# A change to a kernel

A Trainium2 kernel in raw Bass. Each change is traced through the code before it is run; then its result is given, and at the end why.

## The inputs

The reference program's inputs, by name, type and shape:

~~~text
x: float32 [16, 112, 256]
ctx_1024: float32 [16, 375, 256]
g_xattn: float32 [2]
g_ffn: float32 [2]
L0_xattn_ln_gamma: float32 [256]
L0_xattn_ln_beta: float32 [256]
L0_xattn_w_q: float32 [256, 1024]
L0_xattn_w_kv: float32 [256, 2048]
L0_xattn_w_out: float32 [1024, 256]
L0_xattn_b_out: float32 [256]
L0_xattn_gate: float32 [1]
L0_ffn_w_freq_real: float32 [256, 256]
L0_ffn_w_freq_imag: float32 [256, 256]
L0_ffn_bias: float32 [256]
L1_xattn_Wq: float32 [256, 256]
L1_xattn_bq: float32 [256]
L1_xattn_Wk: float32 [256, 256]
L1_xattn_bk: float32 [256]
L1_xattn_Wv: float32 [256, 256]
L1_xattn_bv: float32 [256]
L1_ffn_scale: float32 [256]
L1_ffn_gate_w: float32 [16, 256]
L1_ffn_gate_b: float32 [16]
L1_ffn_mlp1_w: float32 [16, 512, 256]
L1_ffn_mlp1_b: float32 [16, 512]
L1_ffn_mlp2_w: float32 [16, 256, 256]
L1_ffn_mlp2_b: float32 [16, 256]
~~~

## The kernel

This version passes the check below. Parts that the changes do not touch are left out, as marked.

~~~python
from contextlib import ExitStack
import numpy as np
import concourse.bass as bass
from concourse import mybir
F32 = mybir.dt.float32
F32R = mybir.dt.float32r
I32 = mybir.dt.int32
ALU = mybir.AluOpType
ACT = mybir.ActivationFunctionType
AX = mybir.AxisListType
B, TQ, D = 16, 112, 256
SK = 375
KT = D // 128
NH, DH = 16, 64
NP = NH // 2
INNER = NH * DH
KEYT, NKEY = 125, 3
SKE = SK + 1
NE, TOPK = 16, 4
# ... lines 20 to 32 left out
AB_WIDTH = 40
# ... lines 34 to 37 left out
XB, YB = 6, 10
# ... lines 39 to 51 left out
class Event:
    def __init__(self, handle, per, unit=1):
        self.handle, self.per, self.unit = handle, per, unit
    def wait_ge(self, eng, step, k, shift=0):
        n = step.off + shift
        fixed = (self.per * n + k) * self.unit
        if step.reg is None:
            if fixed > 0:
                eng.wait_ge(self.handle, fixed)
        else:
            eng.wait_ge(self.handle, step.reg * (self.per * self.unit) + fixed)
    def done(self, ins):
        ins.then_inc(self.handle, self.unit)
class Step:
    def __init__(self, reg, off, par, heads=True, tail=True, load=True):
        self.reg, self.off, self.par = reg, off, par
        self.heads, self.tail, self.load = heads, tail, load
# ... lines 69 to 74 left out
class Chain:
    def __init__(self, eng, semaphore):
        self.eng, self.semaphore, self.n = eng, semaphore, 0
    def __call__(self, ins):
        ins.then_inc(self.semaphore, 1)
        self.n += 1
    def wait_ge(self):
        self.eng.wait_ge(self.semaphore, self.n)
class Count:
    def __init__(self, handle):
        self.handle = handle
    def wait_ge(self, eng, n):
        if n > 0:
            eng.wait_ge(self.handle, n)
    def done(self, ins):
        ins.then_inc(self.handle, 1)
PERIOD = 2 * NP
BATCH = [Step(None, b, b % 2) for b in range(B)]
def due(slot, at):
    b, rest = divmod(slot - at, PERIOD)
    return BATCH[b] if rest == 0 and 0 <= b < B else None
# ... lines 96 to 100 left out
def build(nc, x, ctx, g_xattn, g_ffn, ln_gamma, ln_beta, w_q, w_kv, w_out, b_out, gate, w_re, w_im,
# ... lines 102 to 104 left out
    with top:
        def sb(name, shape, dt=F32, scope=top):
            return scope.enter_context(nc.sbuf_tensor(name, shape, dt))
        def sem(name):
            return top.enter_context(nc.semaphore(name))
        def event(name, per, unit=1):
            return Event(sem(name), per, unit)
        ident = sb("ident", [128, 128])
        earlier = sb("earlier", [128, NE, NE])
# ... lines 114 to 138 left out
        base = nc.dram_tensor("base", (B * TQ, D), F32).ap()
# ... lines 140 to 142 left out
        def load_expert(eng, n):
            (room, slot), e = ROOMS[n], TURN[n]
            at = room[:, slot * 1024:(slot + 1) * 1024]
# ... lines 146 to 157 left out
        def turn_half(eng, n, half, bank):
            room, slot = ROOMS[n]
            at = room[:, slot * 1024 + half * 512:slot * 1024 + (half + 1) * 512]
# ... lines 161 to 176 left out
        def weights_turned(eng, n):
            for half in range(2):
                c_wlo.wait_ge(eng, 2 * S_USE[n] + half - 1)
                c_wt.done(turn_half(eng, n, half, WB[half]))
        def weights_high(eng, n):
            for half in range(2):
                c_wt.wait_ge(eng, 2 * S_USE[n] + half + 1)
                c_whi.done(eng.activation(split_place(n, half, 0), WB[half][:, :], ACT.Copy))
        def weights_low(eng, n):
            for half in range(2):
                c_whi.wait_ge(eng, 2 * S_USE[n] + half + 1)
                c_wlo.done(eng.tensor_tensor(split_place(n, half, 1), WB[half][:, :],
                                             split_place(n, half, 0).bitcast(F32), ALU.subtract))
        program(nc, sb, event, sem, banks, ident, k_low, qx_lo, zeros, earlier, ones, seen, sel, tile_f, wkv, stage_w, tile_bufs,
# ... lines 191 to 194 left out
def program(nc, sb, event, sem, banks, ident, k_low, qx_lo, zeros, earlier, ones, seen, sel, tile_f, wkv, stage_w, tile_bufs,
            b1_r, w_e, zb, c_wt, c_wlo, turn_half, split_place, weights_turned, weights_high, weights_low, load_expert, base, entries,
# ... lines 197 to 200 left out
    with scope:
        def t(name, shape, dt=F32):
            return sb(name, shape, dt, scope)
        wkv_hi, wkv_lo = wkv
        wq = t("wq", [128, KT, INNER])
# ... lines 206 to 210 left out
        ctxT_lo[0] = t("ctxT_lo0", [128, KT, SKE], F32R)
        for n in (1, 2):
# ... lines 213 to 223 stand in the diff
        oT = t("oT", [128, NP, TQ])
        ctxT_hi[1] = t("ctxT_hi1", [128, KT, SKE], F32R)
        ctxT_lo[1] = t("ctxT_lo1", [128, KT, SKE], F32R)
        ctx_in[0] = t("ctx_in0", [128, NKEY, D])
# ... lines 228 to 235 left out
        negmax = t("negmax", [TQ, NH])
        rowsum = t("rowsum", [TQ, NH])
        rinv = t("rinv", [TQ, NH])
        ln_h = t("ln_h", [TQ, 12])
        xb0 = t("xb0", [128, D])
        qk_hi = t("qk_hi", [128, KT, TQ], F32R)
# ... lines 242 to 254 stand in the diff
        GAMMA, BETA, BQ, BK, RMS = range(5)
        row_rms = t("row_rms", [128, D])
        gbrow = t("gbrow", [128, NE])
        gt = t("gt", [128, 7])
        consts = t("consts", [128, 3])
        before = t("before", [TQ, TQ], F32R)
# ... lines 261 to 267 stand in the diff
        cmp_a = t("cmp_a", [TQ, NE, NE])
        cmp_b = t("cmp_b", [TQ, NE, NE])
# ... lines 270 to 278 left out
        at = t("at", [TQ, TOPK], I32)
        row = t("row", [TQ, D])
# ... lines 281 to 287 stand in the diff
        first, sums, plan = t("first", [TQ, NE]), t("sums", [TQ, 4]), t("plan", [TQ, 2])
        need = cmp_b
        onehot = t("onehot", [TQ, 2, NE])
        first_i, first_p_i = t("first_i", [TQ, 1], I32), t("first_p_i", [TQ, 1], I32)
# ... lines 292 to 297 stand in the diff
        KV = [ps_kv[:, n, :] for n in range(2)]
        OT = ps_ot[:, 0, :]
        TL = ps_ot[:, 1, :]
# ... lines 301 to 304 left out
        T, H, Y = S, PT, OT
# ... lines 306 to 311 left out
        s_b2 = sem("s_b2")
# ... lines 313 to 318 left out
        s_wkv_lo = [sem(f"s_wkv_lo{n}") for n in range(4)]
        s_su_pe = sem("s_su_pe")
# ... lines 321 to 327 stand in the diff
        f_z = [sem(f"f_z{n}") for n in range(YB)]
        f_zb = [sem(f"f_zb{n}") for n in range(B)]
# ... lines 330 to 336 left out
        e_x = event("e_x", 1, 16)
        e_ctx = event("e_ctx", 1, 16)
        kv_pe, kv_act, kv_dve = sem("kv_pe"), sem("kv_act"), sem("kv_dve")
        e_mv_h = event("e_mv_h", 1)
        e_rs_h = event("e_rs_h", 1)
        e_xn = event("e_xn", 1)
        f_q, f_k = sem("f_q"), [sem(f"f_k{n}") for n in range(2)]
        e_s = event("e_s", NP)
        e_max = event("e_max", NP)
        e_exp = event("e_exp", NH)
        e_rinv = event("e_rinv", NP)
        e_prob = event("e_prob", NP)
        e_pt_pe = event("e_pt_pe", NP)
# ... lines 350 to 355 stand in the diff
        e_tl_act = event("e_tl_act", 7)
        e_tl_dve = event("e_tl_dve", 6)
        e_mv_t = event("e_mv_t", 3)
        e_rs_t = event("e_rs_t", 3)
        e_n = event("e_n", 3)
        e_n3 = event("e_n3", 1)
        e_xb = event("e_xb", 3)
        e_bias1 = event("e_bias1", 1)
        e_gmax = event("e_gmax", 1)
        e_gexp = event("e_gexp", 1)
        e_route = event("e_route", 1)
        e_pool = event("e_pool", 1)
        e_mask = event("e_mask", 1)
        e_seen = event("e_seen", 1)
        e_sent = event("e_sent", 1)
        e_at = event("e_at", 1)
        scale_h = float(DH) ** -0.5
        scale_1 = float(D) ** -0.5
        PASSES = ((0, 0), (0, 1), (1, 0))
        HI_HI, HI_LO, LO_HI = (slice(at, at + NE) for at in (0, 32, 64))
# ... lines 376 to 383 stand in the diff
        KV_AT = (("v", 1, 0), ("x", 0, -5), ("k", 2, 1), ("q", 0, -3), ("r", 0, 36), ("k", 7, 10),
                 ("v", 3, 6), ("q", 1, 3), ("v", 4, 9), ("c", 0, -5), ("c", 1, -4), ("k", 5, 7),
                 ("k", 0, -3), ("v", 2, 2), ("e", 0, 39), ("k", 4, 5), ("v", 5, 10), ("k", 6, 9),
                 ("k", 3, 3), ("k", 1, -1), ("v", 0, -1))
        KV_ONCE = [("w", 2 * n + half, B - 1, at) for n, at in ON_KV.items() for half in range(2)]
# ... lines 389 to 394 left out
        AT_T0A = 19
        FIRST, LAST = AT_LN, PERIOD * (B - 1) + 56
# ... lines 397 to 403 stand in the diff
            own += [(BATCH[b], kind, n) for kind, n, b, at in KV_ONCE if PERIOD * b + at == slot]
            return [use for use in own if use[0]]
        AT_PLAN = {PLANNED[0]: tuple(range(41, 51)), PLANNED[1]: (40, 41, 41, 42, 42, 43, 43, 44, 44, 45)}
        AT_LIST_P, AT_LIST = 46, {PLANNED[0]: 52, PLANNED[1]: 47}
        KV_ORDER = [(kind, n, step.off) for slot in range(FIRST, LAST) for step, kind, n in kv_groups(slot)]
        KV_USE = {use: i for i, use in enumerate(KV_ORDER)}
        KV_HI, KV_LO, ONLY_DVE = [0], [0], "enpol"
        for kind, n, b in KV_ORDER:
            KV_HI.append(KV_HI[-1] + int(kind not in ONLY_DVE))
            KV_LO.append(KV_LO[-1] + int(kind != "x"))
        Q_MOVES, K_MOVES = 2 * 16, 2 * 16
        def queries(b, half):
            return Q_MOVES * (2 * b + half)
        def keys(b, p):
            return K_MOVES * ((NP * b + p) // 2)
        def use_of(step, kind, n):
            return KV_USE[kind, n, step.off]
# ... lines 421 to 427 left out
        ST_WK, ST_RE, ST_IM, ST_COS, ST_SIN, ST_NSIN, ST_A, ST_B = range(0, 8 * KT, KT)
# ... lines 429 to 440 left out
        def wait_turned(eng, n):
            if n in ON_S:
                c_wt.wait_ge(eng, 2 * S_USE[n] + 2)
            else:
                eng.wait_ge(kv_pe, use_of(BATCH[B - 1], "w", 2 * n + 1) + 1)
# ... lines 446 to 463 left out
        def _(eng):
# ... lines 465 to 475 left out
            def store_base(b):
                eng.wait_ge(kv_dve, KV_LO[use_of(BATCH[b], "e", 0) + 1])
                eng.dma_start(base[b * TQ:(b + 1) * TQ, :], base_row[:, :]).then_inc(f_base, 16)
# ... lines 479 to 495 left out
            def move(step, kind, n):
# ... lines 497 to 504 left out
                if kind == "k":
                    eng.wait_ge(kv_dve, KV_LO[use_of(step, kind, n) + 1])
# ... lines 507 to 510 left out
            STAGED = {4: (ST_WK, Wk1, ld_stage), 5: (ST_A, Wq1, ld_stage), 8: (ST_RE, w_re, ld_dft),
                      9: (ST_COS, dft[0], ld_dft), 10: (ST_IM, w_im, ld_dft), 11: (ST_SIN, dft[1], ld_dft),
                      12: (ST_NSIN, dft[2], ld_dft)}
            for g in range(FIRST, LAST_BODY + 13):
# ... lines 515 to 517 left out
                if g == -7:
                    e_xn.wait_ge(eng, BATCH[0], 1)
# ... lines 520 to 523 left out
                if g in STAGED:
                    at, w, sem_ = STAGED[g]
                    load(stage[:, at:at + KT, :], wide(w), sem_)
                if 13 <= g < 17:
                    rows_ = slice((g - 13) * 256, (g - 12) * 256)
# ... lines 529 to 546 left out
                if nx and nx.off >= 2:
                    e_xn.wait_ge(eng, BATCH[nx.off - 1], 1)
                    e_xb0.wait_ge(eng, BATCH[nx.off - 2], 1)
                    load_x(nx.off)
                nx = due(g, -16)
                if nx and nx.off >= 2:
                    eng.wait_ge(kv_pe, use_of(BATCH[nx.off - 1], "c", 0) + 1)
                    if nx.off >= 3:
                        e_tl.wait_ge(eng, BATCH[nx.off - 3], 8)
# ... lines 556 to 568 left out
            eng.wait_ge(kv_pe, max(use_of(BATCH[B - 1], "k", NP - 1), use_of(BATCH[B - 1], "v", 5)) + 1)
# ... lines 570 to 573 left out
            for k in range(TILES):
# ... lines 575 to 578 left out
                if k in (0, N_A):
                    eng.wait_ge(kv_dve, OWNED[plan_of(k)])
# ... lines 581 to 586 left out
                if k in PAD_AT:
                    eng.wait_ge(s_pad, 1)
                    eng.wait_ge(s_blank, 1)
# ... lines 590 to 594 left out
            eng.wait_ge(f_base, 16 * B)
            eng.dma_start(base_sb[0:TQ, :, :], base.rearrange("(b t) d -> t b d", t=TQ)).then_inc(f_base_in, 16)
# ... lines 597 to 611 left out
            for n in range(YB):
                eng.wait_ge(f_z[n], 16 * len(range(n, TILES, YB)))
            eng.wait_ge(f_out, 16 * B)
        @block.gpsimd
        def _(eng):
# ... lines 617 to 628 left out
            eng.affine_select(out=ident[:, :], in_=ident[:, :], compare_op=ALU.not_equal, fill=1.0,
                              base=0, pattern=[[-1, 128]], channel_multiplier=1).then_inc(s_ident, 1)
            def constants():
# ... lines 632 to 639 left out
                for c in range(TOPK):
                    eng.memset(choice[:, c:c + 1], float(c))
                eng.iota(region_i[:, :], pattern=[[REGION, NE]], base=0, channel_multiplier=0)
                eng.iota(small_i[:, 0:NE], pattern=[[TILE, NE]], base=TILE, channel_multiplier=0)
                eng.iota(small_i[:, NE:2 * NE], pattern=[[REGION // TILE, NE]], base=0, channel_multiplier=0)
                eng.iota(small_i[:, 2 * NE:2 * NE + 1], pattern=[[0, 1]], base=0, channel_multiplier=1
                         ).then_inc(s_zero, 1)
                eng.wait_ge(s_zero, 2)
                eng.tensor_copy(region[:, :], region_i[:, :])
# ... lines 649 to 657 stand in the diff
                                  base=0, pattern=[[1, NE], [-1, NE]], channel_multiplier=0).then_inc(s_zero, 1)
            def tail(g):
                tb = due(g, 21)
                if tb:
                    e_xb.done(eng.tensor_tensor(xb1[:, :], x1[:, :], rows[0:TQ, 1, :], ALU.add))
                tb = due(g, 22)
                if tb:
                    e_mv_t.wait_ge(eng, tb, 2)
                    e_rs_t.done(eng.tensor_tensor(ln_t[:, 9:10], ln_t[:, 8:9], consts[0:TQ, 0:1], ALU.pow))
                tb = due(g, 32)
# ... lines 668 to 674 stand in the diff
                    e_xb.done(eng.tensor_tensor(xm[:, :], xm[:, :], x3[:, :], ALU.add))
            def tail_end(g):
                tb = due(g, 19)
# ... lines 678 to 684 left out
                if tb:
                    e_mv_t.wait_ge(eng, tb, 3)
                    e_rs_t.done(eng.tensor_tensor(ln_t[:, 10:12], ln_t[:, 8:10],
                                                  consts[0:TQ, 0:1].broadcast_to([TQ, 2]), ALU.pow))
                tb = due(g, 34)
                if tb:
# ... lines 691 to 693 left out
                    e_n.wait_ge(eng, tb, 3)
                    for c in range(TOPK):
                        eng.tensor_scalar(entry[:, c, PLACE:PLACE + 1], tile_f[0:TQ, :], float(TOPK),
                                          float(tb.off * TQ * TOPK + c), ALU.mult, ALU.add)
                    e_sent.done(eng.tensor_tensor(row[:, :], tn[:, :], row_rms[0:TQ, :], ALU.mult))
                tb = due(g, 38)
                if tb:
                    eng.wait_ge(kv_dve, KV_LO[use_of(tb, "r", 0) + 1])
                    e_seen.done(eng.tensor_tensor(seen[:, :], seen[:, :].bitcast(F32), mask[:, :].bitcast(F32), ALU.add))
                for c in range(TOPK):
                    tb = due(g, AT_SEND[c])
                    if tb:
# ... lines 706 to 709 left out
                        eng.indirect_dma_start(
                            entries.rearrange("n (t k) -> (n t) k", k=2),
                            bass.IndirectOffsetOnAxis(at[:, c:c + 1], 0), entry[:, c, :], None
                            ).then_inc(f_sent, 16)
# ... lines 714 to 719 stand in the diff
                if g == AT_ZEROS:
                    eng.memset(zeros, 0.0).then_inc(s_fill, 1)
                if g == AT_FILL:
                    eng.wait_ge(s_su, len(SETUP))
                    eng.memset(filler[:, :, :], 0.0)
                    eng.iota(filler_i[:, :], pattern=[[1, 2 * TILE]], base=PLACES, channel_multiplier=2 * TILE
# ... lines 726 to 728 left out
            def tile(k):
                j = k - 6
                if 0 <= j < TILES:
                    n = ORDER[j]
                    eng.wait_ge(kv_dve, listed_by(j))
                    c_yb.wait_ge(eng, j + 1)
                    eng.indirect_dma_start(places[:, :], bass.IndirectOffsetOnAxis(place_i[:, n:n + 1], 0),
                                           ysb[:, j % YB, :], None).then_inc(f_z[j % YB], 16)
            def lists(g):
                if g == PERIOD * PLANNED[1] + AT_LIST_P:
                    eng.wait_ge(s_plan, 2)
                    eng.wait_ge(kv_pe, use_of(BATCH[PLANNED[0]], "l", 0) + 1)
                    eng.wait_ge(f_sent, 16 * TOPK * B)
# ... lines 742 to 757 left out
            for g in range(FIRST, LAST):
# ... lines 759 to 761 left out
                nx = due(g, AT_LN)
                if nx:
                    e_mv_h.wait_ge(eng, nx, 1)
                    e_rs_h.done(eng.tensor_tensor(ln_h[:, 9:10], ln_h[:, 8:9], consts[0:TQ, 0:1], ALU.pow))
# ... lines 766 to 771 stand in the diff
                        e_rinv.wait_ge(eng, st, p + 1)
                        e_prob.done(eng.tensor_tensor(
                            prob[0:TQ, p % 2, :, :], prob[0:TQ, p % 2, :, :],
                            rinv[:, 2 * p:2 * p + 2].unsqueeze(2).broadcast_to([TQ, 2, SK]), ALU.mult))
# ... lines 776 to 807 left out
        def _(eng):
# ... lines 809 to 814 left out
            def split(n):
                eng.wait_ge(ld_wkv[n], 16)
                eng.activation(w_kv_part(wkv_hi, n), w_kv_part(w_kv_in, n), ACT.Copy).then_inc(s_wkv, 1)
            def projection(step, kind, n):
# ... lines 819 to 823 left out
                if kind == "x":
                    for k in range(KT):
                        ins = eng.activation(xnT[:, k, :], bank[:, k * TQ:(k + 1) * TQ], ACT.Identity,
                                             bias=cols[:, BETA, k:k + 1], scale=cols[:, GAMMA, k:k + 1])
                if kind == "r":
                    eng.activation(rT[HI_HI, :], bank[0:NE, 0:TQ], ACT.Copy)
                    ins = eng.activation(rT[HI_LO, :], bank[0:NE, 0:TQ], ACT.Copy)
                if kind == "w":
                    if n == 2 * 1:
                        e_xb0.wait_ge(eng, BATCH[B - 1], 1)
                    ins = eng.activation(split_place(n // 2, n % 2, 0), bank[:, :], ACT.Copy)
                if kind == "c":
                    ins = eng.activation(ctxT_hi[step.par][:, n, 0:SK], bank[:, 0:SK], ACT.Copy)
                if kind == "q":
                    for head in range(2):
                        own = slice(64 * head, 64 * head + 64)
                        ins = eng.activation(
                            qx_hi[own, head, n * NP // 2:(n + 1) * NP // 2, :].rearrange("p a t -> p (a t)"),
                            bank[own, 0:NP // 2 * TQ], ACT.Copy, scale=scale_h)
                if kind == "k":
# ... lines 844 to 851 stand in the diff
                e_pt_pe.wait_ge(eng, st, p - 1)
                for half in range(2):
                    h = 2 * p + half
                    e_exp.done(eng.activation(prob[0:TQ, p % 2, half, :], S[0:TQ, half, 0:SK], ACT.Exp,
                                              bias=negmax[:, h:h + 1], accum_out=rowsum[:, h:h + 1]))
            def normed(tb, n):
                e_tl.wait_ge(eng, tb, n + 1)
                e_tl_act.done(eng.activation(nT[:, :, :].rearrange("p k t -> p (k t)"),
                                             TL[:, 0:KT * TQ], ACT.Copy, scale=-0.5))
            def tail(g):
                tb = due(g, 22)
# ... lines 863 to 902 left out
            def tile(k):
# ... lines 904 to 912 left out
                if 0 <= j < TILES:
                    n = ORDER[j]
                    eng.wait_ge(kv_dve, listed_by(j))
                    c_y.wait_ge(eng, j + 1)
                    if j >= YB:
                        eng.wait_ge(f_z[j % YB], 16 * (j // YB))
                    c_yb.done(eng.activation(ysb[:, j % YB, :], Y[:, 0:D], ACT.Copy,
                                             scale=weight[:, n:n + 1]))
            for g in range(FIRST, LAST):
# ... lines 922 to 929 left out
                if g == 20:
                    eng.wait_ge(ld_b1, 32)
# ... lines 932 to 946 stand in the diff
                    for step, kind, n in kv_groups(g):
                        projection(step, kind, n)
                    for p in range(NP):
                        st = due(g, AT_S[p])
                        if st:
                            exponents(st, p)
                    for p in range(NP):
                        st = due(g, AT_PT[p])
                        if st:
                            e_pt_pe.wait_ge(eng, st, p + 1)
                            e_o.wait_ge(eng, st, p)
                            e_pt_hi.done(eng.activation(
                                pT_hi[:, :, :, :].rearrange("p h k t -> p h (k t)"),
                                PT[0:KEYT, :, 0:NKEY * TQ], ACT.Copy))
                    tail_end(g)
                else:
                    for p in range(NP):
# ... lines 964 to 974 stand in the diff
                        if st:
                            exponents(st, p)
                    for p in range(NP):
                        st = due(g, AT_PT[p])
                        if st:
                            e_pt_pe.wait_ge(eng, st, p + 1)
                            e_o.wait_ge(eng, st, p)
                            e_pt_hi.done(eng.activation(
                                pT_hi[:, :, :, :].rearrange("p h k t -> p h (k t)"),
                                PT[0:KEYT, :, 0:NKEY * TQ], ACT.Copy))
                    for k in SLOT_TILES.get(g - LAST_BODY, ())[:1]:
# ... lines 986 to 989 left out
                if g - LAST_BODY in S_AT:
# ... lines 991 to 999 left out
        def _(eng):
            ch, ct = Chain(eng, s_ch), Chain(eng, s_ct)
            eng.memset(qx_lo[64:128, :, :, :].bitcast(F32), 0.0).then_inc(s_low, 1)
            def setup(n):
                eng.wait_ge(s_su_pe, n + 1)
                at = {0: ST_WK, 1: ST_A, 4: ST_A, 5: ST_B}.get(n)
                if n in (0, 1):
                    ins = eng.tensor_copy(stage[:, at:at + KT, :].rearrange("p k n -> p (k n)"), TL[:, :])
                if n == 2:
                    eng.tensor_copy(nT[:, :, :], cols[:, BQ, :].unsqueeze(2).broadcast_to([128, KT, TQ]))
                    ins = eng.tensor_scalar(wqk[:, :, :].rearrange("p k n -> p (k n)"), TL[:, :],
                                            scale_1, None, ALU.mult)
                if n == 3:
                    eng.tensor_scalar(qbk[:, :], TL[:, 0:KT], scale_1, None, ALU.mult)
                    eng.tensor_copy(kbq[:, :], TL[:, KT:2 * KT])
                    for m in range(HT):
                        half = slice(m * 128, (m + 1) * 128)
# ... lines 1017 to 1021 left out
                    ins = eng.tensor_copy(gwT[:, :, :].rearrange("p k n -> p (k n)"),
                                          TL[:, AT_GW:AT_GW + KT * NE])
                if n in (4, 5):
                    ins = eng.tensor_scalar(stage[:, at:at + KT, :].rearrange("p k n -> p (k n)"),
                                            TL[:, :], 1.0 / D, None, ALU.mult)
                if n == 6:
                    ins = eng.tensor_copy(fmix[:, :, :].rearrange("p k n -> p (k n)"), TL[:, :])
                ins.then_inc(s_su, 1)
            def projection(step, kind, n):
# ... lines 1031 to 1037 left out
                if kind == "r":
                    eng.tensor_tensor(rT[LO_HI, :], bank[0:NE, 0:TQ], rT[HI_HI, :].bitcast(F32), ALU.subtract)
                    ins = eng.tensor_tensor(pos[:, :], bank[0:TQ, 256:256 + NE], region[:, :], ALU.add)
                if kind == "n":
                    ins = eng.tensor_copy(n_e[:, :], bank[0:TQ, 0:NE])
                if kind == "o":
                    which = PLANNED.index(step.off)
                    own = slice((TILE_A, TILE_B)[which], (TILE_B, TILE_P)[which])
# ... lines 1046 to 1048 left out
                    ins = eng.tensor_copy(owner_i[:, 2 * which * AB_WIDTH:2 * (which + 1) * AB_WIDTH],
                                          bank[0:1, 0:2 * AB_WIDTH])
                if kind == "l":
                    which = PLANNED.index(step.off)
                    own = slice((TILE_A, TILE_B)[which], (TILE_B, TILE_P)[which])
                    wide = (N_A, N_B)[which]
                    eng.tensor_copy(place_i[:, own], bank[:, 0:wide])
                    ins = eng.tensor_copy(weight[:, own], bank[:, wide:2 * wide])
                if kind == "p":
                    eng.tensor_copy(place_i[:, TILE_P:TILES], bank[:, PLACE * N_P:(PLACE + 1) * N_P])
# ... lines 1059 to 1066 stand in the diff
                                            split_place(n // 2, n % 2, 0).bitcast(F32), ALU.subtract)
                if kind == "c":
                    ins = eng.tensor_tensor(ctxT_lo[step.par][:, n, 0:SK], bank[:, 0:SK],
                                            ctxT_hi[step.par][:, n, 0:SK].bitcast(F32), ALU.subtract)
                if kind == "q":
                    for head in range(2):
                        own = slice(64 * head, 64 * head + 64)
                        pairs = slice(n * NP // 2, (n + 1) * NP // 2)
                        ins = eng.scalar_tensor_tensor(
# ... lines 1076 to 1078 left out
                            ALU.subtract)
                if kind == "k":
                    if keys(step.off, n):
                        eng.wait_ge(f_k[n % 2], keys(step.off, n))
# ... lines 1083 to 1091 stand in the diff
                chain.wait_ge()
                chain(eng.bn_aggr(at[:, 6:8], at[:, 0:6]))
                chain.wait_ge()
# ... lines 1095 to 1099 left out
            def ahead(g):
                nx = due(g, AT_LN)
# ... lines 1102 to 1106 left out
                nx = due(g, AT_XN)
# ... lines 1108 to 1149 left out
            def tail(g):
# ... lines 1151 to 1176 left out
                if tb:
# ... lines 1178 to 1180 left out
                    eng.wait_ge(kv_dve, KV_LO[use_of(tb, "r", 0) + 1])
# ... lines 1182 to 1256 left out
            def make_plan(tb, n):
                early = tb.off == PLANNED[0]
                if n == 0:
                    wide_sum(full[:, :], over(n_e[:, :]), along(steps[:, :]), ALU.is_ge)
                    if not early:
                        ct(eng.tensor_tensor(todo[:, :], n_e[:, :], region[:, :], ALU.add))
                        ct.wait_ge()
                        eng.tensor_copy(pad_i[:, :], todo[:, :]).then_inc(s_pad, 1)
# ... lines 1265 to 1267 left out
                if n == 1 and not early:
                    eng.wait_ge(s_pad, 1)
# ... lines 1270 to 1277 left out
                    eng.tensor_copy(first_p_i[:, :], sums[:, 0:1]).then_inc(s_plan, 1)
# ... lines 1279 to 1301 left out
                if n == 7:
                    ct(eng.tensor_scalar(plan[:, 0:1], sums[:, 1:2], NE - 1.0, None, ALU.min))
                    ct(eng.tensor_scalar(sums[:, 2:3], sums[:, 1:2], NE - 0.5, NONE - float(SURE[1] - N_A),
                                         ALU.is_ge, ALU.mult))
                    ct.wait_ge()
                    ct(eng.scalar_tensor_tensor(sums[:, 3:4], sums[:, 0:1], tile_f[0:TQ, :], sums[:, 2:3], ALU.add,
                                                ALU.add))
                    ct.wait_ge()
                if n == 8:
                    ct(eng.tensor_scalar(plan[:, 1:2], sums[:, 3:4], float(NONE), float(TILE), ALU.min, ALU.mult))
                    ct.wait_ge()
                    eng.tensor_copy(first_i[:, :], sums[:, 3:4]).then_inc(s_plan, 1)
                if n == 9 and early:
                    ct(eng.tensor_scalar(take[:, :], span[:, 0, :], -1.0, float(N_A), ALU.mult, ALU.add))
                    ct.wait_ge()
                    ct(eng.scalar_tensor_tensor(take[:, :], take[:, :], 0.0, full[:, :], ALU.max, ALU.min))
                    ct.wait_ge()
                if n == 9 and not early:
# ... lines 1320 to 1329 stand in the diff
                x, s, own = turns(k)
                if x or s:
                    c_hi.wait_ge(eng, k + 1)
                    c_lo.done(eng.tensor_tensor(tT_lo[:, k % 2, own], T[:, k % 2, own],
                                                tT_hi[:, k % 2, own].bitcast(F32), ALU.subtract))
# ... lines 1335 to 1344 left out
            for g in range(FIRST, LAST):
# ... lines 1346 to 1363 left out
                if g == AT_B2:
                    eng.wait_ge(ld_w, 16 * N_W)
                    eng.wait_ge(s_zero, 3)
                    ch(eng.tensor_copy(b2[HI_HI, :], base_row[0:NE, :]))
                    eng.tensor_copy(b2[LO_HI, :], base_row[0:NE, :])
                    ch.wait_ge()
                    eng.tensor_tensor(b2[HI_LO, :], base_row[0:NE, :], b2[HI_HI, :].bitcast(F32), ALU.subtract
                                      ).then_inc(s_b2, 1)
                tail_first(g)
                for p in range(NP):
                    st = due(g, AT_S[p])
                    if st:
                        e_s.wait_ge(eng, st, p + 1)
                        e_max.done(eng.tensor_reduce(negmax[:, 2 * p:2 * p + 2], S[0:TQ, :, 0:SK], AX.X,
                                                     ALU.max, negate=True))
                for p in range(NP):
                    st = due(g, AT_S[p] + 1)
                    if st:
                        e_exp.wait_ge(eng, st, 2 * p + 2)
# ... lines 1383 to 1388 stand in the diff
                        e_pt_hi.wait_ge(eng, st, p + 1)
                        e_pt_lo.done(eng.tensor_tensor(
                            pT_lo[:, :, :, :].rearrange("p h k t -> p h (k t)"),
                            PT[0:KEYT, :, 0:NKEY * TQ],
                            pT_hi[:, :, :, :].bitcast(F32).rearrange("p h k t -> p h (k t)"),
                            ALU.subtract))
                for step, kind, n in kv_groups(g):
                    projection(step, kind, n)
                for k in SLOT_TILES.get(g - LAST_BODY, ())[:1]:
# ... lines 1398 to 1401 left out
                if g - LAST_BODY in S_AT:
                    weights_low(eng, S_AT[g - LAST_BODY])
                for tb in (BATCH[b] for b in PLANNED):
# ... lines 1405 to 1421 left out
        def _(eng):
# ... lines 1423 to 1475 left out
            def projection(step, kind, n):
# ... lines 1477 to 1484 left out
                if kind == "e":
                    eng.wait_ge(kv_dve, KV_LO[use_of(step, "r", 0) + 1])
                    if step is ZERO:
                        eng.wait_ge(s_b2, 1)
# ... lines 1489 to 1492 left out
                if kind == "k" and n == 0:
                    eng.wait_ge(kv_dve, KV_LO[use_of(step, "c", 1) + 1])
# ... lines 1495 to 1499 left out
                if kind == "v" and n % NKEY == 0 and step is ZERO:
                    eng.wait_ge(s_wkv_lo[2 + n // NKEY], 1)
                if use >= 2:
                    if KV_ORDER[use - 2][0] not in ONLY_DVE:
                        eng.wait_ge(kv_act, KV_HI[use - 1])
                    if KV_ORDER[use - 2][0] != "x":
                        eng.wait_ge(kv_dve, KV_LO[use - 1])
# ... lines 1507 to 1561 left out
                if kind == "v":
                    j, half = n % NKEY, n // NKEY
# ... lines 1564 to 1568 left out
            def out_projection(tb, pairs):
                e_oT.wait_ge(eng, tb, pairs[-1] + 1)
# ... lines 1571 to 1574 left out
            def tail(tb, n):
# ... lines 1576 to 1584 left out
                if n in (1, 3, 9):
                    e_n.wait_ge(eng, tb, {1: 1, 3: 2, 9: 3}[n])
# ... lines 1587 to 1629 left out
            def load_experts(k):
                n = FULL_AT[k] - plan_of(k) * N_A
                if n % GROUP == 0:
                    which = plan_of(k)
                    if n == 0:
                        eng.wait_ge(kv_dve, OWNED[which])
# ... lines 1636 to 1642 left out
            def tile(k):
                x, s, own = turns(k)
                if k == 0:
                    c_wlo.wait_ge(eng, 2 * len(ON_S))
                    eng.wait_ge(kv_dve, KV_LO[use_of(BATCH[B - 1], "w", 2 * max(ON_KV) + 1) + 1])
# ... lines 1648 to 1692 left out
            for g in range(FIRST, LAST):
# ... lines 1694 to 1696 left out
                for p in range(NP):
                    st = due(g, AT_S[p])
                    if st:
                        eng.wait_ge(f_q, queries(st.off, p // 4) + Q_MOVES)
                        if p % 4 == 0:
                            eng.wait_ge(kv_dve, KV_LO[use_of(st, "q", p // 4) + 1])
# ... lines 1703 to 1728 left out
                for n, at, last_at in T_LATE:
                    tb = also(g, at, last_at)
                    if tb:
                        tail(tb, n)
                tb = due(g, AT_T0A)
# ... lines 1734 to 1738 left out
                for p in range(NP):
                    st = due(g, AT_O[p])
                    if st:
# ... lines 1742 to 1756 stand in the diff
                        e_exp.wait_ge(eng, BATCH[B - 1], NH)
                    weights_turned(eng, S_AT[g - LAST_BODY])
                for k in SLOT_TILES.get(g - LAST_BODY, ())[1:]:
# ... lines 1760 to 1762 left out
            eng.wait_ge(kv_dve, KV_LO[len(KV_ORDER)])
# ... lines 1764 to 1795 left out
~~~

## The check

Each version is built for the chip and then run in the instruction-level simulator with its race detector on. The run must end, and the outputs must be finite and agree with the reference within bounds. A version can fail by a data race, a semaphore race, a deadlock, NaN or inf, wrong values, a read of memory that it has not written, or a refusal by the build. The simulator fills memory that was never written with NaN and refuses most reads of bytes that still belong to an earlier tile. The race detector takes semaphore waits and drains, with what follows from them, as order. Queue order serves between TensorE's matmuls and transposes, except in the row-tile case below; on another engine it does not order a compute instruction's write after an earlier compute instruction's read, whatever the distance. It also counts as data races, when nothing orders them, two engines on one PSUM bank and 32-partition quadrant, reads included; two matmuls from different row tiles of one tiling mode into one bank and quadrant; and two Pool instructions in which different Q7 cores both read or both write the same 16 partitions, the cores being counted from each operand's start partition. A wait on an engine's compute instruction covers its earlier compute instructions. Most reads of SBUF or PSUM bytes last written under another tensor's name are refused, padding included.

## Change 1, to the kernel above

~~~diff
--- before.py
+++ after.py
@@ -213,11 +213,10 @@
             ctx_in[n] = t(f"ctx_in{n}", [128, NKEY, D])
         kx = t("kx", [128, NP, 2, SKE], F32R)
         qx_hi = t("qx_hi", [128, 2, NP, TQ], F32R)
-        v_hi = t("v_hi", [128, NKEY, INNER], F32R)
-        v_lo = t("v_lo", [128, NKEY, INNER], F32R)
+        vx = t("vx", [128, NKEY, NH, 2, DH], F32R)
         prob = t("prob", [128, 2, 2, SK])
-        pT_hi = t("pT_hi", [KEYT, 2, NKEY, TQ], F32R)
-        pT_lo = t("pT_lo", [KEYT, 2, NKEY, TQ], F32R)
+        pTx = t("pTx", [KEYT, 2, 2, NKEY, TQ], F32R)
+        pT_hi, pT_lo = (pTx[:, n, :, :, :] for n in range(2))
         wo = t("wo", [128, NP, D])
         with ExitStack() as place:
             base_sb = sb("base_sb", [128, B, D], F32, place)
@@ -242,13 +241,14 @@
         qk_lo = t("qk_lo", [128, KT, TQ], F32R)
         prob1 = t("prob1", [TQ, SK])
         prob1T = t("prob1T", [KEYT, NKEY, TQ])
+        numbers = prob1T[0:TQ, :, :].rearrange("p k t -> p (k t)")
+        number_i, done_by = numbers[:, 0:12 * YB].bitcast(I32), numbers[:, 12 * YB:24 * YB]
         region_i = t("region_i", [TQ, NE], I32)
         small_i = t("small_i", [128, 3 * NE], I32)
         xb1 = xb2 = t("xb12", [TQ, D])
         x1 = x2 = x3 = t("x123", [TQ, D])
         n1 = n2 = tn = t("n12t", [TQ, D])
         n3 = prob1[:, 0:D]
-        base_row = t("base_row", [TQ, D])
         gwT = t("gwT", [128, KT, NE])
         b2 = t("b2", [128, D], F32R)
         cols = t("cols", [128, 5, KT])
@@ -261,7 +261,7 @@
         region = t("region", [TQ, NE])
         choice = t("choice", [TQ, TOPK])
         ln_t = t("ln_t", [TQ, 14])
-        xm = t("xm", [TQ, D])
+        base_row = xm = t("xm", [TQ, D])
         nT = t("nT", [128, KT, TQ])
         sm1 = t("sm1", [TQ, 8])
         gl = t("gl", [TQ, NE])
@@ -281,7 +281,6 @@
         entry = t("entry", [TQ, TOPK, 2])
         steps = t("steps", [TQ, NE])
         e_tiles = t("e_tiles", [TQ, NE])
-        done_by = t("done_by", [TQ, YB, 12])
         n_e, full, take, todo = (t(name, [TQ, NE]) for name in ("n_e", "full", "take", "todo"))
         span = t("span", [TQ, 2, NE])
         past = t("past", [TQ, 2, NE])
@@ -292,6 +291,8 @@
         done_i, pad_i = t("done_i", [TQ, YB], I32), t("pad_i", [TQ, NE], I32)
         place_i, plan_p = t("place_i", [128, TILES], I32), t("plan_p", [TQ, 1])
         weight = t("weight", [128, TILES])
+        o_sum = t("o_sum", [64, 2, TQ])
+        o_add = t("o_add", [64, 2, TQ])
         filler = stage_w[:, 0:4 * TILE].rearrange("p (n k) -> p n k", k=2)
         filler_i = stage_w[:, 6 * TILE:8 * TILE].bitcast(I32)
         ps_kv, S, PT, ps_ot = banks
@@ -321,7 +322,7 @@
         s_su = sem("s_su")
         s_sel = sem("s_sel")
         s_fill, f_filled, f_spare, f_zero = sem("s_fill"), sem("f_filled"), sem("f_spare"), sem("f_zero")
-        s_pad, s_blank = sem("s_pad"), sem("s_blank")
+        s_pad, s_blank, s_numbers = sem("s_pad"), sem("s_blank"), sem("s_numbers")
         s_plan, f_list, f_list_p = sem("s_plan"), [sem(f"f_list{n}") for n in range(2)], sem("f_list_p")
         f_bias, f_base, f_base_in = sem("f_bias"), sem("f_base"), sem("f_base_in")
         f_x = [sem(f"f_x{n}") for n in range(XB)]
@@ -350,6 +351,7 @@
         e_pt_hi = event("e_pt_hi", NP)
         e_pt_lo = event("e_pt_lo", NP)
         e_o = event("e_o", NP)
+        e_o_low, e_o_add, e_o_sum = (event(name, NP) for name in ("e_o_low", "e_o_add", "e_o_sum"))
         e_oT = event("e_oT", NP)
         e_xb0 = event("e_xb0", 1)
         e_tl = event("e_tl", 11)
@@ -376,8 +378,8 @@
         ctxT = (ctxT_hi, ctxT_lo)
         qx = (qx_hi, qx_lo)
         qk = (qk_hi, qk_lo)
-        vv = (v_hi, v_lo)
-        pT = (pT_hi, pT_lo)
+        v_heads = vx[:, :, :, :, :].rearrange("p k h j d -> p k j h d")
+        O_ALL = OT[:, 0:4 * TQ].rearrange("p (h j t) -> p h j t", h=2, j=2)
         AT_S = [2 * p for p in range(NP)]
         AT_PT = [2 * p + 3 for p in range(NP)]
         AT_O = [2 * p + 4 for p in range(NP)]
@@ -397,7 +399,7 @@
         LAST_BODY = PERIOD * (B - 1)
         AT_ZEROS, AT_FILL, AT_BIAS, AT_B2 = 5, 20, 24, 24
         AT_SEND = (41, 42, 43, 44)
-        AT_BLANK = LAST_BODY + 24
+        AT_BLANK, AT_NUMBERS = LAST_BODY + 24, LAST_BODY + 38
         ZERO = BATCH[0]
         def kv_groups(slot):
             own = [(due(slot, at), kind, n) for kind, n, at in KV_AT]
@@ -649,9 +651,6 @@
                 eng.tensor_copy(steps[:, :], small_i[0:TQ, 0:NE])
                 eng.tensor_copy(e_tiles[:, :], small_i[0:TQ, NE:2 * NE])
                 eng.tensor_copy(tile_f[:, :], small_i[:, 2 * NE:2 * NE + 1])
-                for n in range(YB):
-                    for j in range(12):
-                        eng.memset(done_by[:, n, j:j + 1], float(n + YB * j))
                 eng.affine_select(out=before[:, :], in_=before[:, :].bitcast(F32), compare_op=ALU.is_gt, fill=0.0,
                                   base=0, pattern=[[1, TQ]], channel_multiplier=-1)
                 eng.affine_select(out=earlier[:, :, :], in_=earlier[:, :, :], compare_op=ALU.is_gt, fill=0.0,
@@ -668,7 +667,9 @@
                 if tb:
                     e_n3.wait_ge(eng, tb, 1)
                     if tb.off:
-                        eng.wait_ge(kv_dve, KV_LO[KV_USE["e", 0, tb.off - 1] + 1])
+                        eng.wait_ge(f_base, 16 * tb.off)
+                    else:
+                        eng.wait_ge(s_b2, 1)
                     e_pool.done(eng.tensor_tensor(xm[:, :], n3[:, :],
                                                   gt[0:TQ, 6:7].broadcast_to([TQ, D]), ALU.mult))
                     e_pool.wait_ge(eng, tb, 1)
@@ -714,6 +715,11 @@
                         eng.indirect_dma_start(
                             rows_by_expert[:, :], bass.IndirectOffsetOnAxis(at[:, c:c + 1], 0), row[:, :], None
                             ).then_inc(f_sent_rows, 16)
+                if g == AT_NUMBERS:
+                    e_n.wait_ge(eng, BATCH[B - 1], 3)
+                    eng.iota(number_i, pattern=[[1, 12 * YB]], base=0, channel_multiplier=0).then_inc(s_numbers, 1)
+                    eng.wait_ge(s_numbers, 1)
+                    eng.tensor_copy(done_by, number_i).then_inc(s_numbers, 1)
                 if g == AT_BLANK:
                     e_tl_dve.wait_ge(eng, BATCH[B - 1], 1)
                     eng.memset(xb0[:, :], 0.0).then_inc(s_blank, 1)
@@ -766,6 +772,15 @@
                 for k in SLOT_TILES.get(g - LAST_BODY, ()):
                     tile(k)
                 tail(g)
+                for p in range(NP):
+                    st = due(g, AT_O[p] + 1)
+                    if st:
+                        e_o_add.wait_ge(eng, st, p + 1)
+                        e_o_sum.wait_ge(eng, st, p + 1)
+                        for half in range(2):
+                            last = eng.tensor_tensor(oT[64 * half:64 * half + 64, p, :], o_sum[:, half, :],
+                                                     o_add[:, half, :], ALU.add)
+                        e_oT.done(last)
                 for p in range(NP):
                     st = due(g, AT_S[p] + 1)
                     if st:
@@ -844,8 +859,9 @@
                     eng.activation(kx[:, n, 0, :], bank[:, 0:SKE], ACT.Copy)
                     ins = eng.activation(kx[0:64, n, 1, :], bank[64:128, 0:SKE], ACT.Copy)
                 if kind == "v":
-                    ins = eng.activation(v_hi[0:KEYT, n % NKEY, n // NKEY * 512:(n // NKEY + 1) * 512],
-                                         bank[0:KEYT, :], ACT.Copy)
+                    heads = slice(n // NKEY * NP, (n // NKEY + 1) * NP)
+                    ins = eng.activation(v_heads[0:KEYT, n % NKEY, 0, heads, :],
+                                         bank[0:KEYT, :].rearrange("p (h d) -> p h d", d=DH), ACT.Copy)
                 ins.then_inc(kv_act, 1)
             def exponents(st, p):
                 e_max.wait_ge(eng, st, p + 1)
@@ -932,15 +948,6 @@
                 if g in AT_SPLIT:
                     split(AT_SPLIT.index(g))
                 if g % 2 == 0:
-                    for p in range(NP):
-                        st = due(g, AT_O[p] + 1)
-                        if st:
-                            e_o.wait_ge(eng, st, p + 1)
-                            for half in range(2):
-                                rows_ = slice(64 * half, 64 * half + 64)
-                                last = eng.activation(oT[rows_, p, :], OT[rows_, half * TQ:(half + 1) * TQ],
-                                                      ACT.Copy)
-                            e_oT.done(last)
                     tail(g)
                     for k in SLOT_TILES.get(g - LAST_BODY, ())[:1]:
                         tile(k)
@@ -964,11 +971,9 @@
                         st = due(g, AT_O[p] + 1)
                         if st:
                             e_o.wait_ge(eng, st, p + 1)
-                            for half in range(2):
-                                rows_ = slice(64 * half, 64 * half + 64)
-                                last = eng.activation(oT[rows_, p, :], OT[rows_, half * TQ:(half + 1) * TQ],
-                                                      ACT.Copy)
-                            e_oT.done(last)
+                            e_oT.wait_ge(eng, st, p)
+                            e_o_low.done(eng.activation(o_sum[:, :, :], O_ALL[64:128, :, 0, :], ACT.Copy))
+                            e_o_add.done(eng.activation(o_add[:, :, :], O_ALL[0:64, :, 1, :], ACT.Copy))
                     tail(g)
                     for p in range(NP):
                         st = due(g, AT_S[p])
@@ -1059,8 +1064,6 @@
                     ins = eng.tensor_copy(weight[:, TILE_P:TILES], bank[:, WEIGHT * N_P:(WEIGHT + 1) * N_P])
                 if kind == "e":
                     e_xb.wait_ge(eng, step, 3)
-                    if step.off:
-                        eng.wait_ge(f_base, 16 * step.off)
                     ins = eng.tensor_tensor(base_row[:, :], bank[0:TQ, 0:D], xm[:, :], ALU.add)
                 if kind == "w":
                     ins = eng.tensor_tensor(split_place(n // 2, n % 2, 1), bank[:, :],
@@ -1083,9 +1086,10 @@
                     ins = eng.tensor_tensor(k_low[:, n % 2, :], bank[:, 0:SKE],
                                             kx[:, n, 0, :].bitcast(F32), ALU.subtract)
                 if kind == "v":
-                    at = slice(n // NKEY * 512, (n // NKEY + 1) * 512)
-                    ins = eng.tensor_tensor(v_lo[0:KEYT, n % NKEY, at], bank[0:KEYT, :],
-                                            v_hi[0:KEYT, n % NKEY, at].bitcast(F32), ALU.subtract)
+                    heads = slice(n // NKEY * NP, (n // NKEY + 1) * NP)
+                    ins = eng.tensor_tensor(v_heads[0:KEYT, n % NKEY, 1, heads, :],
+                                            bank[0:KEYT, :].rearrange("p (h d) -> p h d", d=DH),
+                                            v_heads[0:KEYT, n % NKEY, 0, heads, :].bitcast(F32), ALU.subtract)
                 ins.then_inc(kv_dve, 1)
             def stats(chain, src, at):
                 chain(eng.bn_stats(at[:, 0:6], src))
@@ -1320,10 +1324,10 @@
                     ct(eng.tensor_scalar(sums[:, 0:1], span[:, 1, NE - 1:NE], float(N_A + N_P),
                                          float(N_A + B_FIRST + N_P), ALU.add, ALU.max))
                     ct.wait_ge()
-                    ct(eng.tensor_tensor(done_by[:, :, :], sums[:, 0:1].unsqueeze(2).broadcast_to([TQ, YB, 12]),
-                                         done_by[:, :, :], ALU.is_gt))
-                    ct.wait_ge()
-                    ct(eng.tensor_reduce(span[:, 0, 0:YB], done_by[:, :, :], AX.X, ALU.add))
+                    eng.wait_ge(s_numbers, 2)
+                    ct(eng.tensor_tensor(done_by, sums[:, 0:1].broadcast_to([TQ, 12 * YB]), done_by, ALU.is_gt))
+                    ct.wait_ge()
+                    ct(eng.tensor_reduce(span[:, 0, 0:YB], done_by.rearrange("p (j n) -> p n j", n=YB), AX.X, ALU.add))
                     ct.wait_ge()
                     eng.tensor_scalar(done_i[:, :], span[:, 0, 0:YB], 16.0, None, ALU.mult).then_inc(s_plan, 1)
             def tile(k):
@@ -1383,6 +1387,11 @@
                         e_rinv.done(eng.reciprocal(rinv[:, 2 * p:2 * p + 2], rowsum[:, 2 * p:2 * p + 2]))
                 ahead(g)
                 tail(g)
+                for p in range(NP):
+                    st = due(g, AT_O[p] + 1)
+                    if st:
+                        e_o_low.wait_ge(eng, st, p + 1)
+                        e_o_sum.done(eng.tensor_tensor(o_sum[:, :, :], O_ALL[0:64, :, 0, :], o_sum[:, :, :], ALU.add))
                 for p in range(NP):
                     st = due(g, AT_PT[p])
                     if st:
@@ -1742,15 +1751,13 @@
                         if p % 4 == 0:
                             eng.wait_ge(kv_dve, KV_LO[use_of(st, "v", p // 4 * NKEY + NKEY - 1) + 1])
                         e_pt_lo.wait_ge(eng, st, p + 1)
-                        e_oT.wait_ge(eng, st, p)
-                        n = 0
-                        for i, j in PASSES:
+                        e_o_add.wait_ge(eng, st, p)
+                        e_o_sum.wait_ge(eng, st, p)
+                        for half in range(2):
                             for k in range(NKEY):
-                                n += 1
-                                last = eng.matmul(OT[:, 0:2 * TQ].rearrange("p (h t) -> p h t", t=TQ),
-                                                  vv[i][0:KEYT, k, p * 128:(p + 1) * 128],
-                                                  pT[j][:, :, k, :], start=(n == 1),
-                                                  stop=(n == NKEY * len(PASSES)))
+                                last = eng.matmul(O_ALL[:, half, :, :],
+                                                  vx[0:KEYT, k, 2 * p + half, :, :].rearrange("p j d -> p (j d)"),
+                                                  pTx[:, :, half, k, :], start=(k == 0), stop=(k == NKEY - 1))
                         e_o.done(last)
                 if g - LAST_BODY in S_AT:
                     if g - LAST_BODY == min(S_AT):
~~~

### Trace

1. The diff, hunk by hunk.
- `v_hi`/`v_lo` merge into `vx` [128,3,16,2,64]. `pT_hi`/`pT_lo` become views of `pTx` [125,2,2,3,112].
- `number_i` and `done_by` become views of `prob1T`, columns 0:120 and 120:240.
- `base_row` aliases `xm`, and the old `done_by` tile goes.
- New tiles `o_sum` and `o_add` [64,2,112]. New semaphores `s_numbers`, `e_o_low`, `e_o_add`, `e_o_sum` (8 per batch).
- `v_heads`, and `O_ALL` = `OT[:, 0:448]` as (h, j, t). `AT_NUMBERS` = 240+38 = 278.
- Pool: the memsets go, the `xm` write gets new waits, iota plus copy at slot 278, and two adds write `oT`.
- ScalarE: the `v` write goes to `vx`, the even-slot `oT` block goes, and the odd-slot block copies into `o_sum` and `o_add`.
- VectorE: the `f_base` wait leaves kind "e", the `v` low write moves, the plan reads `done_by`, and a new add goes into `o_sum`.
- TensorE: six matmuls per pair into `O_ALL`, with new waits.

2. Slots. `AT_O[p] + 1` = 2p+5 and PERIOD = 16, so the evacuation slot is always odd. The removed even-slot block never fired, and its `e_o` wait goes with no loss.

3. Matmul shapes and flags. The stationary operand is `vx[0:125, k, 2p+half]` as 128 columns (hi 0:64, lo 64:128). The moving operand is `pTx[:, :, half, k, :]`, [125,2,112]. The output is 128 × 224 fp32, and both halves fill 448 of 512 columns of the one bank `OT`. Half 0 runs k = 0,1,2 to its end before half 1's `start`. The Trainium skill, "PSUM — Partial Sum Buffer", states that a first matmul clears the written-bits over the bank, not the data. Half 0's finished sums stay readable. The terms are hi·hi at `[0:64,:,0]`, lo·hi at `[64:128,:,0]` and hi·lo at `[0:64,:,1]`, the three of `PASSES`. Head 2p+half goes to `oT[64*half:...]`, as before.

4. Who touches bank `OT` for pair p of batch b, with count n = 8b+p+1?
- TensorE writes all four quadrants, then `e_o.done(last)` brings `e_o` to n.
- ScalarE waits for `e_o` ≥ n and `e_oT` ≥ n−1. Copy A reads `O_ALL[64:128, :, 0, :]` (quadrants 2, 3) and brings `e_o_low` to n. Copy B reads `O_ALL[0:64, :, 1, :]` (quadrants 0, 1) and brings `e_o_add` to n.
- VectorE runs `e_o_low.wait_ge(eng, st, p + 1)`, then reads `O_ALL[0:64, :, 0, :]` (quadrants 0, 1) and brings `e_o_sum` to n.

5. Are copy B and the VectorE add ordered? Take b=0, p=0, slot 5. VectorE is released by `e_o_low` = 1, which copy A raises. Copy B is the later ScalarE instruction, so that wait does not cover it. Copy B itself waits only on `e_o` and `e_oT` ≥ 0.
- Could an earlier VectorE wait cover it? `ahead(g)` and `tail(g)` come first in slot 5 and their bodies are left out. `due(5, AT_LN)` gives no batch. ScalarE's next instructions after copy B are its own `tail(g)` (nothing due for batch 0 at slot 5) and the `AT_PT` copy for p=1 (2·1+3 = 5).
- VectorE waits on that copy through `e_pt_hi` only after the new add, in the following loop.
- The reciprocal before it has `AT_S[p]+1` = 5, so p=2, and waits `e_exp` ≥ 6. Those exponents issue in slot 4, before copy B.
- The other direction fails too. Copy B does not wait on `e_o_sum` ≥ 1. For later pairs, `e_oT` ≥ n−1 covers only the previous pair's add.

So a ScalarE read (columns 112:224 and 336:448) and a VectorE read (columns 0:112 and 224:336) share bank `OT`, partitions 0–63, with no order. The skill page named in step 3 says two engines on one bank and quadrant collide, reads against reads and disjoint columns included, and the check counts that as a data race. The pattern repeats at b=7, p=3 (slot 123) and at b=15, p=7 (slot 259). It first appears at slot 5.

6. The rest of the `O` chain. TensorE for pair p waits `e_o_add` ≥ n−1 and `e_o_sum` ≥ n−1, so all three readers finish before the overwrite. Copy A's overwrite of `o_sum` waits `e_oT` ≥ n−1, the last Pool add, which covers the first. Before these matmuls TensorE no longer waits on `e_oT`, since Pool does not read PSUM. The Pool write to `oT[:, p]` must follow the previous batch's `out_projection` reads. It follows `e_o_add`, then `e_o`, then a matmul issued later on TensorE if the projection was issued earlier; those issue lines are partly left out.

7. Operand legality. The VectorE add has one PSUM input and one SBUF input, both from partition 0. Copy A moves partitions 64:128 to 0:64; the `kx[0:64, n, 1, :]` copy has that form and starts on a quadrant boundary. The Pool adds read SBUF only, both inputs from partition 0.
- Both Pool adds read partitions 0:64 with cores 0–3, at columns of different halves.
- Half 1 writes partitions 64:128, with cores 0–3 counted from that start, and half 0 writes 0:64. The two write different partitions.
- Other Pool accesses to `oT` are not among the printed lines. No build refusal follows from what is printed.

8. `base_row = xm`. The setup contents of `base_row[0:NE]` are read at slot 24 for `b2`. The first Pool write of `xm`, at slot 32, waits `s_b2` ≥ 1, which the last of the three reads raises. For b ≥ 1 Pool waits `f_base` ≥ 16b, the store of batch b−1. That store waits on `kv_dve` for "e" of b−1 at slot 16(b−1)+39 = 16b+23, before 16b+32, so the printed waits form no cycle. VectorE's "e" write follows `e_xb` ≥ 3, which follows Pool's `f_base` wait, so the removed wait is covered. The in-place add is element for element.

9. `numbers` in `prob1T`. At slot 278 Pool waits for `e_n` of batch 15 to reach 3. Whether this follows the last TensorE read of `prob1T` is decided by lines left out. The iota gives 0..119, the copy waits `s_numbers` ≥ 1, and VectorE waits ≥ 2. Index j·10+n matches the old `n + YB * j`, and `"p (j n) -> p n j"` sums over j. Both views carry the name `prob1T`, and 240 ≤ 336 columns.

10. Space per partition. `vx` is 24576 B, equal to the old pair, and `pTx` equals its old pair. The change adds 2 × 896 B and removes 1024 + 480 B, a net growth of 288 B. The total cannot be formed from the printed lines.

11. Weighing. The unordered ScalarE and VectorE reads of `OT` quadrants 0–1 in step 5 hold on every schedule, because the detector goes by missing order. They first arise at slot 5, far ahead of the open point at slot 278. A refusal for space is possible but is not supported by a sum. The forecast is a data race by PSUM bank conflict between the `o_add` copy and the `o_sum` add.

Verdict before the run: it fails with a data race (chance of passing: 6 in 100).

### Result

The version failed with a data race.

~~~text
PsumBankConflict: PSUM bank conflict (core 0): DVE READ(ps_ot) and the earlier Activation READ(ps_ot) both use PSUM bank 6, partitions 0-31, and nothing orders them: the earlier instruction is Activation instruction #36 and engine DVE is only synchronized with Activation instructions through #35.
Prior Instruction I-4456 : ACT Activation out=[dt.float32@o_add_set:[[224, 64], [1, 224]]] in=[dt.float32@ps_ot_set+112:[[1024, 64], [224, 2], [1, 112]], 0, 1, 0] func=ActivationFunctionType.Copy  update:S[e_o_add]++1
Current Instruction I-7662 : DVE TensorTensor wait:S[e_o_low]>=1 out=[dt.float32@o_sum_set:[[224, 64], [1, 224]]] in=[dt.float32@ps_ot_set:[[1024, 64], [224, 2], [1, 112]], dt.float32@o_sum_set:[[224, 64], [1, 224]]] op=AluOpType.add  update:S[e_o_sum]++1
~~~

## Trying a fix

Step 5 found this. DVE I-7662 waits `e_o_low` >= 1, raised by Activation #35; I-4456, #36, raises `e_o_add` while reading bank 6. DVE must wait `e_o_add`, which covers both copies. Pool's half-1 write lacks order too: cores 0-3 serve partitions 64-127, where zero-based writes use cores 4-7.

~~~diff
--- before.py
+++ after.py
@@ -352,5 +352,5 @@
         e_pt_lo = event("e_pt_lo", NP)
         e_o = event("e_o", NP)
-        e_o_low, e_o_add, e_o_sum = (event(name, NP) for name in ("e_o_low", "e_o_add", "e_o_sum"))
+        e_o_half, e_o_add, e_o_sum = (event(name, NP) for name in ("e_o_half", "e_o_add", "e_o_sum"))
         e_oT = event("e_oT", NP)
         e_xb0 = event("e_xb0", 1)
@@ -781,5 +781,7 @@
                             last = eng.tensor_tensor(oT[64 * half:64 * half + 64, p, :], o_sum[:, half, :],
                                                      o_add[:, half, :], ALU.add)
-                        e_oT.done(last)
+                            added = (e_o_half, e_oT)[half]
+                            added.done(last)
+                            added.wait_ge(eng, st, p + 1)
                 for p in range(NP):
                     st = due(g, AT_S[p] + 1)
@@ -973,5 +975,5 @@
                             e_o.wait_ge(eng, st, p + 1)
                             e_oT.wait_ge(eng, st, p)
-                            e_o_low.done(eng.activation(o_sum[:, :, :], O_ALL[64:128, :, 0, :], ACT.Copy))
+                            eng.activation(o_sum[:, :, :], O_ALL[64:128, :, 0, :], ACT.Copy)
                             e_o_add.done(eng.activation(o_add[:, :, :], O_ALL[0:64, :, 1, :], ACT.Copy))
                     tail(g)
@@ -1391,5 +1393,5 @@
                     st = due(g, AT_O[p] + 1)
                     if st:
-                        e_o_low.wait_ge(eng, st, p + 1)
+                        e_o_add.wait_ge(eng, st, p + 1)
                         e_o_sum.done(eng.tensor_tensor(o_sum[:, :, :], O_ALL[0:64, :, 0, :], o_sum[:, :, :], ALU.add))
                 for p in range(NP):
~~~

Both ScalarE reads now precede the VectorE read, and the next matmul still waits for all readers. Pool waits before and after its half-1 write, so writes such as `prob` cannot meet it with other cores. Each new wait follows its own increment, so it adds no cycle, and the semaphore total is unchanged. The open risks are space, the left-out readers of `prob1T` before slot 278, and `oT` overwrites. Passing is more likely than not. Chance of passing: 66 in 100.

The patched version passed the check.

The run confirms the bank fault cured: VectorE now waits for both ScalarE copies, giving up their overlap. It does not show that Pool's two waits were needed, since no run reported that fault or tested them alone; they hold back Pool's later work. "Each new wait follows its own increment" fits only those two; VectorE's new wait is on ScalarE's increment. The patched version was not run on a chip.

## Why change 1 failed

The deciding rule comes from the message, and the Trainium skill, "PSUM — Partial Sum Buffer", agrees with it: two engines on one bank and 32-partition quadrant collide, reads against reads and disjoint columns included. Before the change, the printed code evacuated `OT` on ScalarE alone.

By that page a chip would likely be harmed too (not run): the second copy and the add become ready at nearly the same moment, and such an overlap raises `PSUM_COLLISION`, status 1004, with mostly wrong data for the colliding readers.

The trace in hindsight. Step 5 decided it. It rested in part on the left-out bodies of `ahead(g)` and `tail(g)`; the message settles that doubt, since it shows no later Activation instruction covered. Step 10's doubt on space is settled, because the version was built and ran. Steps 6 and 9 rested on left-out lines; the patched version ran past them and passed.

Step 7 compared the two Pool adds only with each other. Their reads of partitions 0:64 use the same cores, but the half-1 write to partitions 64:128 also had to be held against zero-based Pool writes such as `prob`, which reach partitions 64 to 111 with cores 4 to 6. By the check's rule that pair needs order; the first run stopped before any Pool add, so no run showed it.

To carry over. When the evacuation of one PSUM bank is split between ScalarE and VectorE, check that every pair of their accesses to a shared quadrant is ordered, in one direction or the other. Here a wait on the increment of ScalarE's last access, or of a later ScalarE compute instruction, gives that order, and a wait on an earlier increment does not; different columns and read-only access give no protection.
